# A change to a kernel

A Trainium2 kernel in raw Bass. Each change is traced through the code before it is run; then its result is given, and at the end why.

## The inputs

The reference program's inputs, by name, type and shape:

~~~text
x: float32 [4, 512, 512]
fside_BxS2xS2_0: float32 [4, 512, 512]
ctx_1024: float32 [4, 512, 256]
L0_attn_q_weight: float32 [512, 512]
L0_attn_k_weight: float32 [512, 512]
L0_attn_v_weight: float32 [512, 512]
L0_attn_o_weight: float32 [512, 512]
L0_attn_q_bias: float32 [512]
L0_attn_k_bias: float32 [512]
L0_attn_v_bias: float32 [512]
L0_attn_o_bias: float32 [512]
L0_ffn_router_w: float32 [8, 512]
L0_ffn_w1: float32 [2048, 512]
L0_ffn_b1: float32 [2048]
L0_ffn_w2: float32 [512, 2048]
L0_ffn_b2: float32 [512]
~~~

## The kernel

This version passes the check below. Parts that the changes do not touch are left out, as marked.

~~~python
from contextlib import ExitStack
import concourse.bass as bass
from concourse import mybir
F32, BF16, F16, U32 = mybir.dt.float32, mybir.dt.bfloat16, mybir.dt.float16, mybir.dt.uint32
ALU, ACT, AX = mybir.AluOpType, mybir.ActivationFunctionType, mybir.AxisListType
RMAX = bass.bass_isa.ReduceOp.max
P = 128
B, S, D = 4, 512, 512
T = B * S
NT = T // P
CT = D // P
HEADS, DH = 32, 16
CHUNK = 64
NC = T // CHUNK
# ... lines 15 to 19 left out
ROUND = 12582912.0
# ... lines 21 to 31 left out
RING = 4
MROW = 48
Q_PARTS = (0, 0, 1)
K_PARTS = (0, 1, 0)
LOW = 64
# ... lines 37 to 46 left out
def decoder_kernel(nc, x, fside, ctxw, wq, wk, wv, wo, wt, brows, router, w1, b1, w2, b2, out):
    ctx = ExitStack()
    with ctx:
# ... lines 50 to 60 left out
        QTF = slab[2][:, 0:4096].bitcast(BF16)
        XF = [slab[3][:, 1024 * n:1024 * n + 1024] for n in range(1, 4)]
# ... lines 63 to 70 left out
        SWI = slab[3][:, 6144:7680].rearrange("p (m d) -> p m d", d=D)
        CBP = slab[3][:, 0:768].bitcast(BF16).rearrange("p (m d) -> p m d", d=D)
        DGO, SWIO = slab[4][:, 4352:4864], slab[4][:, 4864:5376]
        CBPO = slab[4][:, 4096:4352].bitcast(BF16)
        QP = slab[2][:, 4096:6144].bitcast(F16).rearrange("p (r h q) -> p r h q", r=RING, h=2)
# ... lines 76 to 80 left out
        def tiles(n, lo, width, dt=F32):
# ... lines 82 to 126 left out
        ROWS_A = (B - 1) * NG * GH
        WOT = sb("WOT", [P, CT, D])
        HB = sb("HB", [P, 4, D])
        SWV, SWO = sb("SWV", [P, D]), sb("SWO", [P, D])
# ... lines 131 to 137 left out
        ve, rstd, half = sb("ve", [P, NT]), sb("rstd", [P, NT]), sb("half", [P, NT])
        sw, swi, wamax = sb("sw", [P, 4, CT]), sb("swi", [P, 4, CT]), sb("wamax", [P, CT])
# ... lines 140 to 144 left out
        tm, tmaxb, s0, s0i = sb("tm", [P, NC]), sb("tmaxb", [P, NC]), sb("s0", [P, NC]), sb("s0i", [P, NC])
        s0col = sb("s0col", [P, NT])
        AQ = sb("AQ", [P, 2, CT, NC])
# ... lines 148 to 152 left out
        MT = SWV[0:32, 0:128].bitcast(F16).rearrange("p (a q) -> p a q", a=2)
        rnd = sb("rnd", [P, 4])
        below = rnd[:, 2:4]
        bound, bounds, qk_scale = sb("bound", [P, 4]), sb("bounds", [P, 4]), sb("qk_scale", [P, 4])
# ... lines 157 to 211 left out
        PS = ctx.enter_context(nc.psum_tensor("PS", [P, 8, 512], F32))
        WTRB = PS[:, 4:6, :].rearrange("p a b -> p (a b)").bitcast(BF16).rearrange("p (i o) -> p i o", i=CT)
        QKS = [dram(f"{n}_split", [3, NI, 2 * DH, 2, S], F16) for n in "qk"]
# ... lines 215 to 218 left out
        BCN = B * CT * (S // CHUNK)
        def bc(ap):
            return ap.unsqueeze(2).broadcast_to([P, ap.shape[1], CHUNK])
        def by_chain(ap):
            return ap.rearrange("p (a b t) -> p a b t", a=2, b=2)
        def by_chunk(ap):
            return ap.rearrange("p (n k) -> p n k", k=CHUNK)
# ... lines 226 to 231 stand in the diff
        x_in = [sem(f"x_in{b}") for b in range(B)]
        w_in = [sem(f"w_in{m}") for m in range(4)]
        b_in, wt_in, dgi_ready, hot_ready, swi_ready, swi_out = (
            sem(n) for n in ("b_in", "wt_in", "dgi_ready", "hot_ready", "swi_ready", "swi_out"))
        hot_mm, dgo_ready = sem("hot_mm"), sem("dgo_ready")
        dve_own, pool_own = sem("dve_own"), sem("pool_own")
        consts = sem("consts")
# ... lines 239 to 242 left out
        tm_ready, tmax_ready, qs_ready, q_dve, q_act, q_step = (
            sem(n) for n in ("tm_ready", "tmax_ready", "qs_ready", "q_dve", "q_act", "q_step"))
        cbt_ready, dg_ready, swrow_ready, cb_ready, cbp_ready, ab_ready = (
            sem(n) for n in ("cbt_ready", "dg_ready", "swrow_ready", "cb_ready", "cbp_ready", "ab_ready"))
        qk_mm, qk_scaled, qk_h, qk_l = (sem(n) for n in ("qk_mm", "qk_scaled", "qk_h", "qk_l"))
        bound_ready, bounds_ready, scale_ready, kp_ready, identh_ready = (
            sem(n) for n in ("bound_ready", "bounds_ready", "scale_ready", "kp_ready", "identh_ready"))
        split_out = [sem(f"split_out{r}") for r in range(3)]
        v_mm, v_scaled = sem("v_mm"), sem("v_scaled")
        qk_in = [sem(f"qk_in{r}") for r in range(RING)]
        s_ready, s_free, ms_ready, mt_ready, mt_copied = (
            sem(n) for n in ("s_ready", "s_free", "ms_ready", "mt_ready", "mt_copied"))
        mrow_in = [sem("mrow_in0"), sem("mrow_in1")]
# ... lines 256 to 263 left out
        l_xabs, l_wabs, l_h2, l_max, l_maxt, l_ratio, l_root, l_roots, l_row, l_xs, l_scale, l_xscaled, l_scaled, l_xq, l_wq, l_qt, l_rowt, l_out = (
            sem("l_" + n) for n in ("xabs", "wabs", "h2", "max", "maxt", "ratio", "root", "roots", "row", "xs", "scale", "xscaled", "scaled", "xq", "wq", "qt",
# ... lines 266 to 279 left out
        def steps(eng, body):
            for i in range(RING):
                body(i, i)
            with eng.Fori(1, NI // RING - 1) as n:
                for r in range(RING):
                    body(n * RING + r, r)
            for i in range(NI - RING, NI):
                body(i, i % RING)
# ... lines 288 to 296 left out
            return STBANK[st_turn(t) % 3]
        NORM_BANKS = (0, 1, 2, 3, 0, 1, 2, 3) + STBANK + (0, 1, 2, 3, STBANK[0])
        SPREADS = {1: 1, 2: 1, 3: 1, 5: 1, 6: 1, 7: 1}
        def norm_banks(k):
            return 4 if k < 3 else 2
        def norm_bank(k, n):
# ... lines 303 to 312 stand in the diff
        def exists(j):
            return not isinstance(j, int) or 0 <= j < NI
        def pairs(i, lo=0, hi=8):
            for n in range(lo, hi):
                ahead, x = 1 + (n + FIRST) // 8, (n + FIRST) % 8
                if exists(i + ahead):
                    yield i + ahead, ahead, x, n
        def wait(eng, semaphore, value):
            if not isinstance(value, int) or value > 0:
                eng.wait_ge(semaphore, value)
        block = ctx.enter_context(nc.Block())
        @block.sync
        def _(sp):
            weights = (wq, wk, wv, wo)
            def load_w(m):
                sp.dma_start(WR[:, m % 2], weights[m].rearrange("(o p) d -> p o d", p=P)).then_inc(w_in[m], 16)
            def load_x(b):
                sp.dma_start(X[:, 4 * b:4 * b + 4], x[b].rearrange("(t p) d -> p t d", p=P)).then_inc(x_in[b], 16)
# ... lines 331 to 336 left out
            sp.dma_start(brow[:, :], brows).then_inc(b_in, 16)
            for m in (2, 3):
                sp.wait_ge(wi_ready, m - 1)
                load_w(m)
            for m in range(4):
                sp.dma_start(WT3[:, m] if m < 3 else WOT[:, :, :], wt[m].rearrange("(i p) o -> p i o", p=P)).then_inc(wt_in, 16)
            def load_qk(i, r):
                for a in range(2):
                    for m, dst in enumerate((QP, KP)):
                        src = QKS[m][:, bass.ds(i, 1), DH * a:DH * a + DH].rearrange("s i j h q -> j (s i) (h q)")
                        sp.dma_start(dst[LOW * a:LOW * a + MROW, r].rearrange("p h q -> p (h q)"),
                                     src).then_inc(qk_in[r], 16)
            def store_split(u):
                sp.wait_ge(qk_l, u + 1)
                half, m, o = u // 8, u % 2, u % 8 // 2
# ... lines 352 to 359 stand in the diff
                    sp.wait_ge(split_out[1], 48)
                    load_qk(0, 0)
                    load_qk(1, 1)
                if u == 7:
                    sp.wait_ge(split_out[2], 48)
                    sp.wait_ge(split_out[0], 48 * 2)
# ... lines 366 to 376 stand in the diff
                for h in range(GH):
                    p0 = 64 * (r % 2) + DH * h
                    dst = CTX[p0:p0 + DH, g] if isinstance(i, int) else slab[1][p0:p0 + DH, bass.ds((i - r % 2) * (S // 2), S)]
                    sp.dma_start(dst, CXS[32 * h:32 * h + DH, r % 2]).then_inc(cx_out[r % 2], 16)
                sp.dma_start(DEN[bass.ds(i * GH, GH)], CXS[DH:P:32, r % 2]).then_inc(cx_out[r % 2], 16)
            def body(i, r):
                if exists(i + 3):
                    wait(sp, st_ready, 16 * i)
                    load_qk(i + 3, (r + 3) % RING)
                if exists(i + 1):
                    send_maxima(i + 1, r + 1)
                if not (isinstance(i, int) and i == 0):
# ... lines 389 to 395 stand in the diff
                sp.wait_ge(c, 5 * 16 * (NI // 2))
            sp.dma_start(DENS[ROWS_A:P], DEN[ROWS_A:P]).then_inc(den_in[1], 16)
            sp.wait_ge(pv_done, KB * NI)
            for n in range(LSTEPS):
                if n >= 4:
                    sp.wait_ge(l_wq, n - 3)
                src = (fside, ctxw)[layer(n)][batch(n)]
                sp.dma_start(LW[chain(n)][layer(n)], src.rearrange("(o p) d -> p o d", p=P)).then_inc(lw_in[n % 4], 16)
            sp.wait_ge(l_wmax, LSTEPS)
            sp.dma_start(RWRAW[0:E], router).then_inc(rw_in, 16)
            sp.dma_start(b1col[:, :], b1.rearrange("(j p) -> p j", p=P), allow_slow_non_contiguous=True).then_inc(b12_in, 16)
            sp.dma_start(b2row, b2.unsqueeze(0).broadcast_to([P, D])).then_inc(b12_in, 16)
            sp.wait_ge(x2_done, 3)
            sp.dma_start(WRAW1, w1.rearrange("(c p) f -> p c f", p=P)).then_inc(w1_in, 16)
            for k, b in enumerate((0, 2, 1, 3)):
                sp.wait_ge(x2_done, k + 1)
                sp.dma_start(out[b].rearrange("(t p) d -> p t d", p=P), X[:, 4 * b:4 * b + 4]).then_inc(x2_out, 16)
            sp.wait_ge(logit_mm, B)
            sp.dma_start(WRAW2, w2.rearrange("(j p) o -> p j o", p=P)).then_inc(w2_in, 16)
            sp.wait_ge(y_out, 16 * ST)
        @block.gpsimd
        def _(pool):
# ... lines 418 to 421 left out
            own(nc.gpsimd.memset(half[:, :], -0.5))
            nc.gpsimd.memset(ones[:, :], 1.0).then_inc(consts, 1)
            own(nc.gpsimd.memset(rnd[:, 0:1], ROUND))
            nc.gpsimd.memset(rnd[:, 1:2], -ROUND).then_inc(consts, 1)
            def diagonal(dst, scale, signal):
                nc.gpsimd.tensor_tensor(dst.rearrange("p (o q) -> p o q", q=P),
                                        identf[:, :].unsqueeze(1).broadcast_to([P, CT, P]),
                                        scale.unsqueeze(2).broadcast_to([P, CT, P]), ALU.mult).then_inc(signal, 1)
            def weight_diagonals(m):
                pool.wait_ge(sw_ready, m + 1)
                diagonal(DGI[:, m], swi[:, m], dgi_ready)
                if m == 3:
                    diagonal(DGS[:, 0], sw[:, m], dg_ready)
# ... lines 435 to 437 left out
            def inv_std(lo, hi, k):
                pool.wait_ge(ve_ready, k)
                r, v, h = (by_chain(a[:, :])[:, :, lo:hi] for a in (rstd, ve, half))
# ... lines 441 to 456 left out
            for u in range(NT):
                pool.wait_ge(qk_h, u + 1)
                nc.gpsimd.tensor_tensor(SPLIT[:, u % 3, 1], XF[u % 3], SPLIT[:, u % 3, 0], ALU.subtract).then_inc(qk_l, 1)
            pool.wait_ge(v_scaled, NT)
            own(nc.gpsimd.memset(VST[:, :, :, :, DH:32], 1.0))
            def body(i, r):
                wait(pool, pv_done, KB * (i - 1))
# ... lines 464 to 467 left out
                if isinstance(i, int) and i in (EARLY, EARLY + 1):
                    n = 64 * (i - EARLY)
                    nc.gpsimd.tensor_copy(SPREAD.rearrange("p (r j) -> p r j", j=DH)[:, n:n + 64],
                                          identf[:, n:n + 64].unsqueeze(2).broadcast_to([P, 64, DH])).then_inc(consts, 1)
# ... lines 472 to 487 left out
            def inv_std_of(b, k):
                pool.wait_ge(ve_ready, k)
                t = slice(KB * b, KB * b + KB)
                nc.gpsimd.tensor_tensor(rstd[:, t], ve[:, t], half[:, t], ALU.pow).then_inc(rstd_ready, 1)
# ... lines 492 to 519 left out
            def root_of_norm(k):
                pool.wait_ge(f_sum, k + 1)
                nc.gpsimd.tensor_tensor(froot[:, k:k + 1], froot[:, k:k + 1], half[:, 0:1], ALU.pow).then_inc(f_top, 1)
# ... lines 523 to 536 left out
        def _(dve):
# ... lines 538 to 540 left out
            def weight(m):
                dve.wait_ge(w_in[m], 16)
                own(nc.vector.tensor_reduce(wamax[:, :], WR[:, m % 2], AX.X, ALU.max, apply_absolute_value=True))
                own(nc.vector.tensor_scalar(sw[:, m], wamax[:, :], 1.0 / QMAX, 1e-9, ALU.mult, ALU.max))
                nc.vector.reciprocal(swi[:, m], sw[:, m]).then_inc(sw_ready, 1)
            def statistics(lo, hi):
                for t in range(lo, hi):
                    ins = nc.vector.bn_stats(stats[:, t], X[:, t])
                own(ins)
            def moments(lo, hi):
                for t in range(NT):
                    if lo <= t // KB % 2 < hi:
                        ins = nc.vector.bn_aggr(mv[:, t], stats[:, t])
                own(ins)
                nc.vector.tensor_scalar(by_chain(ve[:, :])[:, :, lo:hi], by_chain(mv[:, :, 1])[:, :, lo:hi], LN_EPS, None,
                                        ALU.add).then_inc(ve_ready, 1)
            def moments_of(b):
# ... lines 558 to 560 left out
                nc.vector.tensor_scalar(ve[:, KB * b:KB * b + KB], mv[:, KB * b:KB * b + KB, 1], LN_EPS, None,
                                        ALU.add).then_inc(ve_ready, 1)
            def normal_rows(k, tiles, first=0):
                for n, t in enumerate(tiles, first):
                    if n >= 4:
                        dve.wait_ge(rows_tr, NT * (k - 1) + n - 3)
                    nc.vector.tensor_scalar(HB[:, n % 4], X[:, t], mv[:, t, 0:1], rstd[:, t:t + 1],
                                            ALU.subtract, ALU.mult).then_inc(rows_ready, 1)
            def extremes(b):
                lo, hi = b * BCN // B, (b + 1) * BCN // B
                _, v = quantised(lo, hi)
                nc.vector.tensor_reduce(small["mx"][:, lo:hi], v, AX.X, ALU.max)
                own(nc.vector.tensor_reduce(small["mn"][:, lo:hi], v, AX.X, ALU.min))
            def bound_of_scores():
                dve.wait_ge(b_in, 16)
                own(nc.vector.memset(bound[:, :], 0.0))
                own(nc.vector.tensor_reduce(bound[:, 0:2], sw[:, 0:2], AX.X, ALU.max))
                own(nc.vector.tensor_reduce(qk_scale[0:4, 0:1], brow[:, :], AX.X, ALU.max, apply_absolute_value=True))
                nc.vector.tensor_scalar(bound[0:4, 2:4], identf[0:4, 0:2], qk_scale[0:4, 0:1], None,
                                        ALU.mult).then_inc(bound_ready, 1)
            def scales_of_scores():
                dve.wait_ge(bounds_ready, 1)
                own(nc.vector.scalar_tensor_tensor(bounds[:, 0:2], bounds[:, 0:2], QK_BOUND, bounds[:, 2:4], ALU.mult, ALU.add))
                nc.vector.scalar_tensor_tensor(qk_scale[:, 2:3], bounds[:, 0:1], QK_TOP ** -2.0, bounds[:, 1:2], ALU.mult,
                                               ALU.mult).then_inc(scale_ready, 1)
                own(nc.vector.reciprocal(bounds[:, 2:4], bounds[:, 0:2]))
                own(nc.vector.tensor_scalar(qk_scale[:, 0:2], bounds[:, 2:4], QK_TOP, None, ALU.mult))
            def chunk_bias_parts(k, ps, scale, part, first=0):
                y = CBY[:, first:first + part.shape[1]]
                dve.wait_ge(cb_ready, k)
                own(nc.vector.tensor_tensor(y, ps, scale, ALU.mult))
                for g in range(2):
                    own(nc.vector.tensor_copy(part, y))
                    ins = nc.vector.scalar_tensor_tensor(part if g else y, part, below[:, g:g + 1], y, ALU.mult, ALU.add)
# ... lines 595 to 600 stand in the diff
                own(nc.vector.tensor_tensor(flat["sc"], flat["mx"], flat["mn"], ALU.add))
                own(nc.vector.tensor_scalar(flat["cbias"], flat["sc"], 0.5, None, ALU.mult))
                own(nc.vector.tensor_tensor(flat["mx"], flat["mx"], flat["cbias"], ALU.subtract))
                own(nc.vector.tensor_tensor(flat["mn"], flat["cbias"], flat["mn"], ALU.subtract))
                own(nc.vector.tensor_tensor(flat["cmax"], flat["mx"], flat["mn"], ALU.max))
                nc.vector.tensor_reduce(tm[:, :].rearrange("p (b n) -> p b n", b=B),
                                        s["cmax"][:, :].rearrange("p (b c n) -> p b n c", b=B, c=CT), AX.X,
# ... lines 608 to 612 left out
                def each_tile(ap):
                    return ap[:, :].rearrange("p (b n) -> p b n", b=B).unsqueeze(2).broadcast_to([P, B, CT, NC // B])
# ... lines 615 to 621 left out
                for j in range(7):
# ... lines 623 to 625 left out
                    own(nc.vector.scalar_tensor_tensor(flat["pw"], flat[now], 1.0, flat["pw"], ALU.add, ALU.mult))
                own(nc.vector.tensor_scalar(s0[:, :], tmaxb[:, :], 1.0 / QMAX, None, ALU.mult))
                own(nc.vector.tensor_tensor(four(s["sc"]), four(s["pw"]), each_tile(s0), ALU.mult))
                own(nc.vector.tensor_scalar(flat["sc"], flat["sc"], 1e-9, None, ALU.max))
                own(nc.vector.reciprocal(flat["inv"], flat["sc"]))
                own(nc.vector.tensor_scalar(s0[:, :], s0[:, :], 1e-9, None, ALU.max))
                own(nc.vector.reciprocal(s0i[:, :], s0[:, :]))
                own(nc.vector.tensor_tensor(flat["mn"].rearrange("p (c b n) -> p c b n", b=B, c=CT), over_channels(s["cbias"]),
                                            s0i[:, :].rearrange("p (b n) -> p b n", b=B).unsqueeze(1).broadcast_to(
                                                [P, CT, B, NC // B]), ALU.mult))
                nc.vector.tensor_copy(CBX[k - 1].rearrange("p c (b g n) -> p (c b) g n", b=B, g=4),
                                      flat["mn"].rearrange("p (c n) -> p c n", n=NC // B).unsqueeze(2).broadcast_to(
                                          [P, CT * B, 4, NC // B]))
                for n, m in enumerate(((0, 1, 2), (3,))[k - 1]):
                    ins = nc.vector.tensor_scalar(pick[n].rearrange("p (b g n) -> p b g n", b=B, g=4),
                                                  s0i[0:4, :].rearrange("p (b n) -> p b n", b=B).unsqueeze(2).broadcast_to(
                                                      [4, B, 4, NC // B]), identf[0:4, m:m + 1], None, ALU.mult)
                ins.then_inc(cbt_ready, 1)
# ... lines 644 to 662 stand in the diff
            dve.wait_ge(hot_mm, 2)
            nc.vector.tensor_copy(hot[:, :], PS[:, 7, :]).then_inc(hot_ready, 1)
            nc.vector.tensor_copy(below[:, :], PS[:, 6, 0:2]).then_inc(hot_ready, 1)
            for b in range(B):
                dve.wait_ge(x_in[b], 16)
                statistics(KB * b, KB * b + KB)
                if b < 2:
                    weight(b)
            bound_of_scores()
            moments(0, 2)
            dve.wait_ge(rstd_ready, 1)
            normal_rows(1, range(NT))
            weight(2)
            weight(3)
            for b in range(B):
                dve.wait_ge(rows_out, KB * (b + 1))
                extremes(b)
            def bias_parts():
                dve.wait_ge(swi_out, 1)
# ... lines 682 to 694 stand in the diff
                nc.vector.tensor_reduce(NM[:, ring].rearrange("p (a x) -> p a x", a=2)[:, :, x], PS[:, bank:bank + 2, :], AX.X,
                                        ALU.max, negate=True).then_inc(s_free, 1)
                if x == 7:
                    dve.wait_ge(s_free, 8 * j + 8)
                    nm = NM[:, ring].rearrange("p (a x) -> p a x", a=2)
                    wait(dve, mt_ready, j)
                    nc.vector.tensor_scalar(MS_PARTS[:, 0], nm, 1.0 / ROW_UNIT, None, ALU.mult).then_inc(ms_ready, 1)
                    dve.wait_ge(ms_ready, 2 * j + 1)
                    nc.vector.scalar_tensor_tensor(MS_PARTS[:, 1], nm, 1.0 / ROW_UNIT, MS_PARTS[:, 0], ALU.mult,
                                                   ALU.subtract).then_inc(ms_ready, 1)
            def turned_maxima(j, ring, bank):
                dve.wait_ge(mt_ready, j + 1)
# ... lines 707 to 726 stand in the diff
                    if n == TURN_STEP and exists(i + 1):
                        turned_maxima(i + 1, (r + 1) % RING, STBANK[TURN % 3])
                if isinstance(i, int) and i == NI - 2:
                    turned_maxima(i + 1, (r + 1) % RING, STBANK[TURN % 3])
            steps(dve, maxima)
            for n in range(B * CT):
                if n == 0:
# ... lines 734 to 739 left out
                nc.vector.scalar_tensor_tensor(CTX[:, n], CTX[:, n], sw[:, 2, n % CT:n % CT + 1], PS[:, NORM_BANKS[n]],
# ... lines 741 to 744 left out
            def bias_parts():
                dve.wait_ge(swi_out, 3)
                chunk_bias_parts(2, PS[:, 7:8], SWIO.unsqueeze(1), CBPO.unsqueeze(1))
            quantise(2, bias_parts)
            def residual(t):
                dve.wait_ge(o_scaled, t + 1)
                nc.vector.tensor_tensor(X[:, t], X[:, t], HB[:, t % 4], ALU.add).then_inc(x1_done, 1)
# ... lines 752 to 765 left out
            def second_norm(n):
                dve.wait_ge(rstd_ready, 2 + n // 4)
                for t in range(4 * batch(n), 4 * batch(n) + 4):
                    nc.vector.tensor_scalar(H2[:, t], X[:, t], mv[:, t, 0:1], rstd[:, t:t + 1], ALU.subtract,
# ... lines 770 to 865 left out
            nc.vector.tensor_reduce(same, identf[:, :].rearrange("p (k e) -> p e k", e=E), AX.X, ALU.add).then_inc(same_ready, 1)
# ... lines 867 to 898 left out
            nc.vector.tensor_tensor(LG, LG, mxl.unsqueeze(2).broadcast_to([P, NT, E]), ALU.subtract).then_inc(lg_ready, 1)
# ... lines 900 to 948 left out
            nc.vector.tensor_scalar(src, SMETA[:, :, 0], -1.0, 0.0, ALU.add, ALU.max).then_inc(sid_ready, 1)
            own(nc.vector.tensor_reduce(SMETA[:, :, 1:4], slot[:, :, 2:RECORD].rearrange("p t (g k) -> p t g k", k=3), AX.X, ALU.add))
            own(nc.vector.tensor_scalar(cnt[:, 0:ST], SMETA[:, :, 0], 0.0, float(T + 1), ALU.is_equal, ALU.mult))
            nc.vector.scalar_tensor_tensor(sid, SMETA[:, :, 0], -1.0, cnt[:, 0:ST], ALU.add, ALU.add).then_inc(sid_ready, 1)
# ... lines 953 to 963 left out
            def low(k):
                raw, hi, lo = piece(k)
                dve.wait_ge(wt_out, k + 1)
                nc.vector.scalar_tensor_tensor(lo, raw, fw[:, k // 4:k // 4 + 1], hi, ALU.mult, ALU.subtract).then_inc(wt_lo, 1)
            low(0)
            low(1)
            def low_rows(t):
                dve.wait_ge(rows_out, 2 * NT + t + 1)
                nc.vector.tensor_tensor(XGT[:, 1, :, P * t:P * t + P], PS[:, 6 + t % 2].rearrange("p (c q) -> p c q", c=CT),
                                        XGT[:, 0, :, P * t:P * t + P], ALU.subtract).then_inc(x_lo, 1)
            for t in range(ST):
                dve.wait_ge(xg_in[t], 16)
                dve.wait_ge(rows_tr, 2 * NT + t - 3)
                nc.vector.tensor_scalar(HB[:, t % 4], XG[:, t], SMETA[:, t, 2:3], SMETA[:, t, 3:4],
                                        ALU.subtract, ALU.mult).then_inc(rows_ready, 1)
# ... lines 979 to 992 left out
            for n in range(2 * FT):
                h, j = n // FT, n % FT
                dve.wait_ge(gelu_out, n + 1)
                nc.vector.scalar_tensor_tensor(HID[h][:, 1, j], HB[:, n % 4], fhid, HID[h][:, 0, j], ALU.mult,
                                               ALU.subtract).then_inc(hid_lo, 1)
                if n in (6, 8, 10, 12):
                    low(n // 2 + 1)
            for t in range(ST):
                dve.wait_ge(f2_mm, t + 1)
                own(nc.vector.scalar_tensor_tensor(YR[:, t % 2], PS[:, 4 + t % 2], fback2, b2row, ALU.mult, ALU.add))
                nc.vector.scalar_tensor_tensor(XG[:, t], YR[:, t % 2], SMETA[:, t, 1:2], XG[:, t], ALU.mult,
                                               ALU.add).then_inc(y_ready, 1)
        @block.tensor
        def _(pe):
# ... lines 1007 to 1017 left out
            nc.tensor.matmul(PS[:, 7, :].rearrange("p (j c) -> p j c", c=CHUNK),
                             COMB,
                             identb[0:8, 0:8].unsqueeze(2).broadcast_to([8, 8, CHUNK]), start=True,
# ... lines 1021 to 1048 left out
            def chunk_bias(k, first, banks):
                pe.wait_ge(cbt_ready, k)
                for n, bank in enumerate(banks):
                    m = first + n
                    for i in range(CT):
                        nc.tensor.matmul(PS[:, bank, :], CBX[k - 1][:, i], WT3[:, m, i] if m < 3 else WOT[:, i],
                                         start=i == 0, stop=False)
                    ins = nc.tensor.matmul(PS[:, bank, :], pick[n], brow[:, :], start=False, stop=True)
                ins.then_inc(cb_ready, 1)
            pe.wait_ge(swi_out, 1)
            pe.wait_ge(wt_in, 64)
            pe.wait_ge(b_in, 16)
            chunk_bias(1, 0, (5, 6, 7))
            pe.wait_ge(hot_ready, 2)
            pe.wait_ge(q_dve, 1)
            def score_pair(j, x, ring, bank):
                if x == 0:
                    pe.wait_ge(qk_in[ring], j * (64 // RING) + (64 - 64 // RING * ring))
                p, t = x // 4, x % 4
                for a in range(2):
                    rows = slice(LOW * a, LOW * a + MROW)
                    ins = nc.tensor.matmul(PS[:, bank + a, :], QP[rows, ring, p, P * t:P * t + P], KP[rows, ring, p, :],
                                           start=True, stop=True)
                ins.then_inc(s_ready, 1)
            def turned_in(j, bank):
                pe.wait_ge(ms_ready, 2 * j + 2)
                nc.tensor.transpose(PS[0:32, bank, 0:64].bitcast(F16), MS, identh).then_inc(mt_ready, 1)
            def early_scores(n, j, x):
                wait(pe, s_free, n)
                score_pair(j, x, j, EARLY_BANK)
            def scores(i, r, lo, hi):
# ... lines 1080 to 1099 stand in the diff
                    b = 2 * half + q
# ... lines 1101 to 1112 stand in the diff
                    pe.wait_ge(v_scaled, u - 1)
# ... lines 1114 to 1124 stand in the diff
                wait(pe, probs, 16 * i + TURN - 2)
                turned_in(j, STBANK[TURN % 3])
            def st_bank_free(i, t):
                n = st_turn(t) - 3
                if n < 0:
                    wait(pe, probs, 16 * (i - 1) + (14, 15, 13)[n + 3] + 1)
                elif n != TURN:
                    pe.wait_ge(probs, 16 * i + (n if n < TURN else n - 1) + 1)
                elif exists(i + 1):
                    pe.wait_ge(mt_copied, i + 2)
                else:
                    pe.wait_ge(probs, 16 * i + n - 2)
            def context(i, r, k, half):
                if half == 0:
                    pe.wait_ge(probs, 16 * i + 2 * DONE[k] + 2)
                    if k == 0:
                        pe.wait_ge(vst_ready, i + 1)
                        wait(pe, cx_copied, i)
                cols = slice(S // 2 * half, S // 2 * half + S // 2)
                for h in range(GH):
                    ins = nc.tensor.matmul(PS[32 * h:32 * h + 32, 6, cols], VST[:, r % 2, k, h, :], PROB[:, k, h, cols],
                                           start=k == half == 0, stop=k == KB - 1, skip_group_check=True)
                if half:
                    ins.then_inc(pv_done, 1)
            def body(i, r):
                if isinstance(i, int) and i == NI - 1:
                    pe.wait_ge(s_free, 8 * NI)
                for s, (k, p) in enumerate(ORDER):
                    if s == 0:
                        pe.wait_ge(mrow_in[r % 2], 16 * (i - r % 2) + 32)
                    scores(i, r, s, s + 1)
                    for a in range(2):
                        st_bank_free(i, 2 * s + a)
                        rows = slice(LOW * a, LOW * a + MROW + 2)
                        nc.tensor.matmul(PS[:, st_bank(2 * s + a), :], KP[rows, r, p, P * k:P * k + P], QP[rows, r, p, :],
                                         start=True, stop=True).then_inc(st_ready, 1)
                    if s < 4 and not (isinstance(i, int) and i == 0):
                        context(i - 1, (r - 1) % RING, 2 + s // 2, s % 2)
# ... lines 1163 to 1166 left out
                    if isinstance(i, int) and i == NI - 1 and s in SPREADS:
                        n = sum(SPREADS[q] for q in SPREADS if q < s)
                        spread(n, n + SPREADS[s])
            def spread(lo, hi):
                for n in range(lo, hi):
                    early = n < ROWS_A * DH // P
                    if n == 0 or n == ROWS_A * DH // P:
                        pe.wait_ge(consts, 6)
                        pe.wait_ge(rd_ready, 1 if early else 2)
# ... lines 1176 to 1192 left out
            pe.wait_ge(q_dve, 3)
            for t in range(NT):
                if t == 8:
                    pe.wait_ge(q_dve, 4)
# ... lines 1197 to 1226 left out
            def turn(n, k):
                c = chain(n)
                ps = PS[:, 4 * c + 2 * (1 - k):4 * c + 2 * (1 - k) + 2].rearrange("p a b -> p (a b)").bitcast(BF16)
# ... lines 1230 to 1344 left out
        def _(act):
# ... lines 1346 to 1354 left out
            def round_weight(m):
# ... lines 1356 to 1358 left out
                for o in range(CT):
                    nc.scalar.activation(WTMP[:, o], WR[:, m % 2, o], ACT.Identity, bias=rnd[:, 0:1],
                                         scale=swi[:, m, o:o + 1]).then_inc(w_scaled, 1)
# ... lines 1362 to 1364 left out
                nc.scalar.activation(WI[:, m % 2], WTMP[:, :, :], ACT.Identity, bias=rnd[:, 1:2]).then_inc(wi_ready, 1)
            def quantise(k):
                lo, hi = Q_DVE, Q_DVE + Q_ACT
                a, _ = quantised(lo, hi)
                act.wait_ge(qs_ready, k)
                for bias, scale in ((small["ind"], None), (None, small["inv"])):
                    for q in range(lo, hi):
                        part, _ = quantised(q, q + 1)
                        nc.scalar.activation(part, part, ACT.Identity, bias=bias[:, q:q + 1] if bias else rnd[:, 0:1],
                                             scale=scale[:, q:q + 1] if scale else 1.0).then_inc(q_step, 1)
                    count_q[0] += hi - lo
                    act.wait_ge(q_step, count_q[0])
                nc.scalar.activation(a, a, ACT.Identity, bias=rnd[:, 1:2]).then_inc(q_step, 1)
                count_q[0] += 1
                act.wait_ge(q_step, count_q[0])
                for q in range(lo, hi):
                    part, _ = quantised(q, q + 1)
                    ins = nc.scalar.activation(QTF[:, CHUNK * q:CHUNK * q + CHUNK], part, ACT.Copy,
                                               scale=small["pws"][:, q:q + 1])
# ... lines 1384 to 1396 left out
            nc.scalar.activation(SWI, PS[:, 0:3], ACT.Copy).then_inc(swi_out, 1)
            act.wait_ge(swrow_ready, 1)
            nc.scalar.activation(SWO[:, :], PS[:, 4], ACT.Copy).then_inc(swi_out, 1)
            quantise(1)
            for u in range(NT):
                act.wait_ge(qk_scaled, u + 1)
                if u >= 3:
                    act.wait_ge(split_out[u % 3], 48 * (u // 3))
                nc.scalar.activation(SPLIT[:, u % 3, 0], XF[u % 3], ACT.Copy).then_inc(qk_h, 1)
                act.wait_ge(v_mm, u + 1)
                nc.scalar.activation(V[:, u // KB, :, u % KB], PS[:, 6 + u % 2].rearrange("p (g c) -> p g c", g=NG), ACT.Copy,
                                     scale=s0col[:, u:u + 1]).then_inc(v_scaled, 1)
            act.wait_ge(scale_ready, 1)
# ... lines 1410 to 1417 stand in the diff
                nc.scalar.activation(CXS[:, r % 2], PS[:, 6, :], ACT.Copy).then_inc(cx_copied, 1)
# ... lines 1419 to 1424 stand in the diff
                    nc.scalar.activation(PROB[:, k, 2 * a + p], PS[:, st_bank(t), :], ACT.Exp,
                                         scale=score_scale).then_inc(probs, 1)
                    if t == 7 and not (isinstance(i, int) and i == 0):
                        copy_context(i - 1, (r - 1) % RING)
            steps(act, body)
            copy_context(NI - 1, RING - 1)
            act.wait_ge(swi_ready, 4)
            nc.scalar.activation(SWIO, PS[:, 6, :], ACT.Copy).then_inc(swi_out, 1)
# ... lines 1433 to 1451 left out
            for n in range(LSTEPS):
# ... lines 1453 to 1460 left out
                for t in range(4):
                    nc.scalar.activation(LW[c][a][:, t], LW[c][a][:, t], ACT.Identity, bias=rnd[:, 0:1],
                                         scale=lin[c][:, 1, t:t + 1]).then_inc(l_scaled, 1)
                act.wait_ge(l_scaled, 4 * n + 4)
                nc.scalar.activation(LWQ[c][a], LW[c][a], ACT.Identity, bias=rnd[:, 1:2]).then_inc(l_wq, 1)
# ... lines 1466 to 1468 left out
                for t in range(4):
                    nc.scalar.activation(xi[:, t], xi[:, t], ACT.Identity, bias=rnd[:, 0:1],
                                         scale=lin[c][:, 0, t:t + 1]).then_inc(l_xscaled, 1)
                act.wait_ge(l_xscaled, 4 * n + 4)
                nc.scalar.activation(LXQ[c][a], xi, ACT.Identity, bias=rnd[:, 1:2]).then_inc(l_xq, 1)
                for k, dst in ((1, LWT), (0, LXT)):
                    ps = PS[:, 4 * c + 2 * (1 - k):4 * c + 2 * (1 - k) + 2].rearrange("p a b -> p (a b)").bitcast(BF16)
                    act.wait_ge(l_qt, 2 * n + 2 - k)
                    nc.scalar.activation(dst[c][a], ps[:, 0:4 * width(n)].rearrange("p (i t) -> p i t", t=S),
                                         ACT.Copy).then_inc(l_out, 1)
            nc.scalar.activation(spare, rnd[:, 0:1], ACT.Exp, scale=0.0).then_inc(lg_exp, 1)
# ... lines 1480 to 1488 left out
            for k in range(4):
                nc.scalar.activation(W1T[:, 0, :, D * k:D * k + D], WRAW1[:, :, D * k:D * k + D], ACT.Copy,
                                     scale=fw[:, 0:1]).then_inc(wt_out, 1)
# ... lines 1492 to 1500 left out
            for n in range(2 * FT):
# ... lines 1502 to 1508 left out
                nc.scalar.activation(HB[:, n % 4], PS[:, n % 4], ACT.Gelu, bias=b1col[:, j:j + 1],
                                     scale=fback1).then_inc(gelu_done, 1)
                act.wait_ge(gelu_done, n + 1)
                nc.scalar.activation(HID[h][:, 0, j], HB[:, n % 4], ACT.Copy, scale=fhid).then_inc(gelu_out, 1)
                if n in (1, 3, 5, 7):
                    k = n // 2
                    act.wait_ge(f_scales, 3)
                    nc.scalar.activation(W2T[:, 0, 4 * k:4 * k + 4], WRAW2[:, 4 * k:4 * k + 4], ACT.Copy,
                                         scale=fw[:, 1:2]).then_inc(wt_out, 1)
# ... lines 1518 to 1545 left out
~~~

## The check

Each version is built for the chip and then run in the instruction-level simulator with its race detector on. The run must end, and the outputs must be finite and agree with the reference within bounds. A version can fail by a data race, a semaphore race, a deadlock, NaN or inf, wrong values, a read of memory that it has not written, or a refusal by the build. The simulator fills memory that was never written with NaN and refuses most reads of bytes that still belong to an earlier tile. The race detector takes semaphore waits and drains, with what follows from them, as order. Queue order serves between TensorE's matmuls and transposes, except in the row-tile case below; on another engine it does not order a compute instruction's write after an earlier compute instruction's read, whatever the distance. It also counts as data races, when nothing orders them, two engines on one PSUM bank and 32-partition quadrant, reads included; two matmuls from different row tiles of one tiling mode into one bank and quadrant; and two Pool instructions in which different Q7 cores both read or both write the same 16 partitions, the cores being counted from each operand's start partition. A wait on an engine's compute instruction covers its earlier compute instructions. Most reads of SBUF or PSUM bytes last written under another tensor's name are refused, padding included.

## Change 1, to the kernel above

~~~diff
--- before.py
+++ after.py
@@ -226,6 +226,7 @@
         def over_channels(ap):
             return ap[:, :].rearrange("p (b c n) -> p c b n", b=B, c=CT)
         Q_HALF, Q_DVE, Q_ACT = 64, 100, 28
+        PASSES = ("bias", "scale", "round", "back")
         def quantised(lo, hi):
             a = slab[1][:, CHUNK * lo:CHUNK * hi]
             return a, by_chunk(a)
@@ -303,10 +304,10 @@
             return n % 4 if k == 2 else 8 - norm_banks(k) + n % norm_banks(k)
         def qk_banks(u):
             return 2 * (u % 2)
-        EARLY_BANK, TURN_BANK = 4, 7
+        EARLY_BANK, TURN_BANK = 4, 6
         EARLY_PAIRS = [(n // 8, n % 8) for n in range(8 + FIRST)]
-        PAIRS_AT = [0] * 5 + [1] * 6 + [2] * 4 + [1]
-        TURN_AT = 14
+        PAIRS_AT = [0] * 7 + [1] * 3 + [2] * 6
+        TURN_AT = 13
         def early_pairs(u):
             first = sum(PAIRS_AT[:u])
             return list(enumerate(EARLY_PAIRS))[first:first + PAIRS_AT[u]]
@@ -352,8 +353,15 @@
                 for slot, part in enumerate((Q_PARTS, K_PARTS)[m]):
                     sp.dma_start(QKS[m][slot].rearrange("(b g) x h q -> (g x h) b q", b=B)[P * o:P * o + P, 2 * half:2 * half + 2],
                                  SPLIT[:, u % 3, part].rearrange("p (b q) -> p b q", b=2)).then_inc(split_out[u % 3], 16)
+            def send_maxima(j, r):
+                wait(sp, mt_copied, j + 1)
+                for a in range(2):
+                    sp.dma_start(QP[LOW * a + MROW:LOW * a + MROW + 2, r % RING].rearrange("c h (t q) -> c (h t) q", t=4),
+                                 MT[16 * a:16 * a + 16, r % 2]).then_inc(mrow_in[r % 2], 16)
             for u in range(NT):
                 store_split(u)
+                if u == TURN_AT:
+                    send_maxima(0, 0)
                 if u == 2:
                     sp.wait_ge(kp_ready, 1)
                     sp.wait_ge(split_out[0], 48)
@@ -366,11 +374,6 @@
                     load_qk(2, 2)
             for r in range(3):
                 sp.wait_ge(split_out[r], 48 * len(range(r, NT, 3)))
-            def send_maxima(j, r):
-                wait(sp, mt_copied, j + 1)
-                for a in range(2):
-                    sp.dma_start(QP[LOW * a + MROW:LOW * a + MROW + 2, r % RING].rearrange("c h (t q) -> c (h t) q", t=4),
-                                 MT[16 * a:16 * a + 16, r % 2]).then_inc(mrow_in[r % 2], 16)
             def send_context(i, r):
                 sp.wait_ge(cx_copied, i + 1)
                 g = (i - r % 2) // 2 if isinstance(i, int) else (i - r % 2) * S
@@ -389,7 +392,6 @@
                     send_context(i - 1, (r - 1) % RING)
                 if isinstance(i, int) and i == EARLY:
                     sp.dma_start(DENS[0:ROWS_A], DEN[0:ROWS_A]).then_inc(den_in[0], 16)
-            send_maxima(0, 0)
             steps(sp, body)
             send_context(NI - 1, RING - 1)
             for c in cx_out:
@@ -595,6 +597,22 @@
                     if g == 0:
                         own(ins)
                 ins.then_inc(cbp_ready, 1)
+            def projection_scales():
+                for m in range(2):
+                    ins = nc.vector.tensor_tensor(AQ[:, m], s0[:, :].unsqueeze(1).broadcast_to([P, CT, NC]),
+                                                  sw[:, m].unsqueeze(2).broadcast_to([P, CT, NC]), ALU.mult)
+                own(ins)
+                nc.vector.tensor_scalar(AQ[:, 0], AQ[:, 0], qk_scale[:, 0:1], DH ** -0.5, ALU.mult, ALU.mult).then_inc(ab_ready, 1)
+                nc.vector.tensor_scalar(AQ[:, 1], AQ[:, 1], qk_scale[:, 1:2], None, ALU.mult).then_inc(ab_ready, 1)
+                dve.wait_ge(ab_ready, 2)
+            def scaled(u):
+                half, m, o = u // 8, u % 2, u % 8 // 2
+                dve.wait_ge(qk_mm, u + 1)
+                if u >= 3:
+                    dve.wait_ge(qk_l, u - 2)
+                ps = PS[:, qk_banks(u):qk_banks(u) + 2].rearrange("p a (n k) -> p (a n) k", k=CHUNK)
+                nc.vector.tensor_tensor(by_chunk(XF[u % 3]), ps, bc(AQ[:, m, o, 16 * half:16 * half + 16]),
+                                        ALU.mult).then_inc(qk_scaled, 1)
             def quantise(k, bias_parts):
                 s = small
                 flat = {n: s[n][:, :] for n in s}
@@ -644,19 +662,30 @@
                 own(nc.vector.tensor_scalar(flat["ind"], flat["cbias"], -1.0, None, ALU.mult))
                 nc.vector.tensor_tensor(four(s["pws"]), four(s["sc"]), each_tile(s0i), ALU.mult).then_inc(qs_ready, 1)
                 dve.wait_ge(qs_ready, k)
-                for lo, hi in ((0, Q_HALF), (Q_HALF, Q_DVE)):
+                def one_pass(kind, lo, hi):
                     part, v = quantised(lo, hi)
-                    own(nc.vector.tensor_tensor(v, v, bc(s["cbias"][:, lo:hi]), ALU.subtract))
-                    own(nc.vector.tensor_tensor(v, v, bc(s["inv"][:, lo:hi]), ALU.mult))
-                    own(nc.vector.tensor_scalar(part, part, ROUND, ROUND, ALU.add, ALU.subtract))
-                    nc.vector.tensor_tensor(by_chunk(QTF[:, CHUNK * lo:CHUNK * hi]), v, bc(s["pws"][:, lo:hi]),
-                                            ALU.mult).then_inc(q_dve, 1)
-                    if lo == 0:
-                        bias_parts()
+                    if kind == "bias":
+                        own(nc.vector.tensor_tensor(v, v, bc(s["cbias"][:, lo:hi]), ALU.subtract))
+                    if kind == "scale":
+                        own(nc.vector.tensor_tensor(v, v, bc(s["inv"][:, lo:hi]), ALU.mult))
+                    if kind == "round":
+                        own(nc.vector.tensor_scalar(part, part, ROUND, ROUND, ALU.add, ALU.subtract))
+                    if kind == "back":
+                        nc.vector.tensor_tensor(by_chunk(QTF[:, CHUNK * lo:CHUNK * hi]), v, bc(s["pws"][:, lo:hi]),
+                                                ALU.mult).then_inc(q_dve, 1)
+                for kind in PASSES:
+                    one_pass(kind, 0, Q_HALF)
+                bias_parts()
                 for u in range(2):
                     ins = nc.vector.tensor_copy(s0col[64 * u:64 * u + 64, :],
                                                 s0[64 * u:64 * u + 64, :].rearrange("p (t u) -> p u t", u=2)[:, u])
                     own(ins)
+                if k == 1:
+                    projection_scales()
+                for u, kind in enumerate(PASSES):
+                    if k == 1:
+                        scaled(u)
+                    one_pass(kind, Q_HALF, Q_DVE)
             own(nc.vector.tensor_copy(COMB.rearrange("p (t j) -> p t j", j=8), identb[0:8, 0:8].unsqueeze(1).broadcast_to([8, 16, 8])))
             own(nc.vector.tensor_copy(GROUP.rearrange("p (b g j) -> p b g j", b=4, g=4),
                                       identf[0:4, 0:4].unsqueeze(1).unsqueeze(3).broadcast_to([4, 4, 4, 8])))
@@ -682,13 +711,6 @@
                 chunk_bias_parts(1, PS[:, 5:7], SWI[:, 0:2], CBP[:, 0:2])
                 chunk_bias_parts(1, PS[:, 7:8], SWI[:, 2:3], CBP[:, 2:3], 2)
             quantise(1, bias_parts)
-            for m in range(2):
-                ins = nc.vector.tensor_tensor(AQ[:, m], s0[:, :].unsqueeze(1).broadcast_to([P, CT, NC]),
-                                              sw[:, m].unsqueeze(2).broadcast_to([P, CT, NC]), ALU.mult)
-            own(ins)
-            nc.vector.tensor_scalar(AQ[:, 0], AQ[:, 0], qk_scale[:, 0:1], DH ** -0.5, ALU.mult, ALU.mult).then_inc(ab_ready, 1)
-            nc.vector.tensor_scalar(AQ[:, 1], AQ[:, 1], qk_scale[:, 1:2], None, ALU.mult).then_inc(ab_ready, 1)
-            dve.wait_ge(ab_ready, 2)
             nc.vector.tensor_copy(identh, identf[:, :]).then_inc(identh_ready, 1)
             def maxima_of_pair(j, x, ring, bank):
                 dve.wait_ge(s_ready, 8 * j + x + 1)
@@ -707,20 +729,15 @@
                 wait(dve, mrow_in[ring % 2], 16 * (j - ring % 2))
                 nc.vector.tensor_copy(MT[:, ring % 2], PS[0:32, bank, 0:64].bitcast(F16)).then_inc(mt_copied, 1)
             for u in range(NT):
-                half, m, o = u // 8, u % 2, u % 8 // 2
+                if u >= len(PASSES):
+                    scaled(u)
                 early = early_pairs(u)
                 for _, (j, x) in early[:1]:
                     maxima_of_pair(j, x, j, EARLY_BANK)
-                dve.wait_ge(qk_mm, u + 1)
-                if u >= 3:
-                    dve.wait_ge(qk_l, u - 2)
-                ps = PS[:, qk_banks(u):qk_banks(u) + 2].rearrange("p a (n k) -> p (a n) k", k=CHUNK)
-                nc.vector.tensor_tensor(by_chunk(XF[u % 3]), ps, bc(AQ[:, m, o, 16 * half:16 * half + 16]),
-                                        ALU.mult).then_inc(qk_scaled, 1)
+                if u == TURN_AT:
+                    turned_maxima(0, 0, TURN_BANK)
                 for _, (j, x) in early[1:]:
                     maxima_of_pair(j, x, j, EARLY_BANK)
-                if u == TURN_AT:
-                    turned_maxima(0, 0, TURN_BANK)
             def maxima(i, r):
                 for j, ahead, x, n in pairs(i):
                     maxima_of_pair(j, x, (r + ahead) % RING, SBANKS[x % 2])
@@ -1080,20 +1097,19 @@
                 for j, ahead, x, n in pairs(i, lo, hi):
                     wait(pe, s_free, 8 * j + x - 1)
                     score_pair(j, x, (r + ahead) % RING, SBANKS[x % 2])
-            for u in range(NT):
+            def projected(u):
                 half, m, o = u // 8, u % 2, u % 8 // 2
                 if u == 8:
                     pe.wait_ge(q_dve, 2)
                     pe.wait_ge(q_act, 1)
-                early = early_pairs(u)
-                for n, (j, x) in early[:1]:
-                    early_scores(n, j, x)
                 if u >= 2:
                     pe.wait_ge(qk_scaled, u - 1)
                 for q in range(2):
                     for i in range(CT):
                         nc.tensor.matmul(PS[:, qk_banks(u) + q, :], WB[:, m, i, P * o:P * o + P], QT[:, 2 * half + q, i],
                                          start=i == 0, stop=False)
+            def projected_bias(u):
+                half, m, o = u // 8, u % 2, u % 8 // 2
                 if u == 0:
                     pe.wait_ge(cbp_ready, 1)
                 for q in range(2):
@@ -1101,12 +1117,7 @@
                     ins = nc.tensor.matmul(PS[:, qk_banks(u) + q, :], CBP[32 * b:32 * b + PARTS, m, P * o:P * o + P],
                                            hot[32 * b:32 * b + PARTS, :], start=False, stop=True)
                 ins.then_inc(qk_mm, 1)
-                for n, (j, x) in early[1:]:
-                    early_scores(n, j, x)
-                if u == TURN_AT:
-                    pe.wait_ge(identh_ready, 1)
-                    pe.wait_ge(v_scaled, u)
-                    turned_in(0, TURN_BANK)
+            def values(u):
                 if u == TURN_AT + 1:
                     pe.wait_ge(mt_copied, 1)
                 if u >= 2:
@@ -1114,11 +1125,33 @@
                 for i in range(CT):
                     nc.tensor.matmul(PS[:, 6 + u % 2, :], QT[:, u // 4, i, P * (u % 4):P * (u % 4) + P], WB[:, 2, i],
                                      start=i == 0, stop=False)
+            def values_bias(u):
                 r0, c0 = 32 * (u // KB), P * (u % KB)
                 if u == 0:
                     pe.wait_ge(cbp_ready, 2)
                 nc.tensor.matmul(PS[:, 6 + u % 2, :], hot[r0:r0 + PARTS, c0:c0 + P], CBP[r0:r0 + PARTS, 2], start=False,
                                  stop=True).then_inc(v_mm, 1)
+            for u in range(2):
+                projected(u)
+                values(u)
+            for u in range(2):
+                projected_bias(u)
+            for u in range(2):
+                values_bias(u)
+            for u in range(2, NT):
+                projected(u)
+                projected_bias(u)
+                early = early_pairs(u)
+                for n, (j, x) in early[:1]:
+                    early_scores(n, j, x)
+                if u == TURN_AT:
+                    pe.wait_ge(identh_ready, 1)
+                    pe.wait_ge(v_scaled, u)
+                    turned_in(0, TURN_BANK)
+                values(u)
+                values_bias(u)
+                for n, (j, x) in early[1:]:
+                    early_scores(n, j, x)
             pe.wait_ge(qk_scaled, NT)
             pe.wait_ge(v_scaled, NT)
             def turn_maxima_of(j, i):
@@ -1410,8 +1443,6 @@
             score_scale = act.alloc_register("score_scale")
             act.load(score_scale, qk_scale[0:1, 2:3].bitcast(mybir.dt.int32))
             act.wait_ge(qk_l, NT)
-            for r in range(3):
-                act.wait_ge(split_out[r], 48 * len(range(r, NT, 3)))
             def copy_context(i, r):
                 act.wait_ge(pv_done, KB * i + KB)
                 wait(act, cx_out[r % 2], 40 * (i - r % 2))
@@ -1419,6 +1450,9 @@
             def body(i, r):
                 for t in range(16):
                     (k, p), a = ORDER[t // 2], t % 2
+                    if isinstance(i, int) and i == 0 and t == 8:
+                        for q in range(3):
+                            act.wait_ge(split_out[q], 48 * len(range(q, NT, 3)))
                     act.wait_ge(st_ready, 16 * i + t + 1)
                     if p == a == 0:
                         wait(act, pv_done, KB * (i - 1) + k + 1)
~~~

### Trace

1. Hunks in order.
- PASSES: a new tuple of four pass names.
- Schedule constants: TURN_BANK 7 to 6, TURN_AT 14 to 13, and a new PAIRS_AT.
- SP: `send_maxima` is defined earlier and called at `u == TURN_AT` inside the store loop; the call before `steps` goes. Touches MT, QP rows 48..49 and 112..113, mrow_in, mt_copied.
- DVE helpers `projection_scales` and `scaled`: AQ, XF, PS banks 0..3, ab_ready, qk_mm, qk_l, qk_scaled.
- DVE `quantise`: first half, `bias_parts`, s0col, then for k == 1 the scales, and `scaled(0..3)` interleaved with the second half's passes.
- DVE main: the old AQ block goes; the loop calls `scaled` only from u = 4; `turned_maxima` moves ahead of `early[1:]`.
- PE: the projection loop is split into `projected`, `projected_bias`, `values`, `values_bias`; for u = 0, 1 the biases come after all four main groups. Touches banks 0..7 and, among others, q_dve, cbp_ready, qk_mm, v_mm.
- ACT: the three split_out waits move from before the steps to i == 0, t == 8.

2. PAIRS_AT: `[0] * 7 + [1] * 3 + [2] * 6` has 16 entries and sums to 3 + 12 = 15; the old list summed 6 + 8 + 1 = 15. So u = 7, 8, 9 take pairs 0, 1, 2; u = 10 takes 3, 4; u = 11 takes 5, 6; u = 12 takes 7, 8; u = 13 takes 9, 10; u = 15 takes 13, 14. The count agrees.

3. Are the eight maxima of j = 0 ready when the turn comes at u = 13? Pair 7, (0, 7), is `early[:1]` of u = 12 on both PE and DVE. DVE then gives ms_ready 1 and 2, and `turned_in(0, ...)` waits for 2. At u = 13 PE issues pair 9 after `wait(pe, s_free, 9)`; pair 8's reduction belongs to DVE's u = 12, so it comes. DVE reduces pair 9, then waits mt_ready 1, which PE supplies without needing pair 10. No cycle here.

4. Is bank 6 free for the turn? `values(12)` uses bank 6 + 12 % 2 = 6. PE waits `v_scaled, u` = 13, which covers ACT's reads for u = 0..12. `values(13)` goes to bank 7. `values(14)` returns to bank 6 behind `pe.wait_ge(mt_copied, 1)`. The bank change is consistent with TURN_AT.

5. SP at u = 13: `store_split(13)` waits qk_l 14, which needs qk_scaled 14, and `scaled(13)` precedes `turned_maxima` on DVE. Then SP waits mt_copied 1. Could ACT be stuck behind stores 14 and 15? To reach v_scaled 13, ACT needs at u = 12 only `split_out[0]` at 48 * 4, from stores 0, 3, 6, 9. Those precede u = 13 on SP, so there is no deadlock. PE's wait for mrow_in[0] at 32 is met by the two DMAs of `send_maxima`.

6. Early `scaled(0..3)` inside `quantise(1)`. `scaled(3)` waits qk_l 1, which needs ACT's SPLIT copy for u = 0 and Pool's subtract; ACT gets there after its own `quantise(1)`, with no wait on DVE's second half in the printed lines. On PE, u = 2 and 3 have half = 0 and QT batch 0, so `q_dve, 2` is not needed until u = 8. `bias_parts()` precedes these calls, so cbp_ready is already counted. AQ is written and waited for by `ab_ready, 2` first. This closes.

7. ACT's waits. Stores 13, 14 and 15 may now still read SPLIT while ACT writes PROB for t = 0..7, because mrow_in no longer follows SP's waits for all stores. The placement of SPLIT and PROB is in left-out lines, so whether the two share bytes cannot be settled. The loop variable is `q`, so `r` is not overwritten.

8. The PE prologue. The new order is projected(0), values(0), projected(1), values(1), then the biases. Who last used banks 6 and 7? PE's `chunk_bias(1, 0, (5, 6, 7))` writes the chunk biases there, and DVE reads them in `bias_parts`: `chunk_bias_parts(1, PS[:, 5:7], ...)` and `chunk_bias_parts(1, PS[:, 7:8], ..., 2)`, each through `own(nc.vector.tensor_tensor(y, ps, scale, ALU.mult))`. DVE's announcement that the reads are finished is `ins.then_inc(cbp_ready, 1)`.

9. Old order: projected main of u = 0 into banks 0 and 1, then `pe.wait_ge(cbp_ready, 1)`, then values of u = 0 into bank 6, then `pe.wait_ge(cbp_ready, 2)`, then at u = 1 bank 7. Both chunk-bias banks were released before the overwrite. New order: `values(0)` runs
`nc.tensor.matmul(PS[:, 6 + u % 2, :], QT[...], WB[:, 2, i], start=i == 0, ...)` for u = 0. Waits ahead of it on PE: swi_out 1, wt_in, b_in, cbt_ready, hot_ready 2, q_dve 1. In `projected(0)` neither `u == 8` nor `u >= 2` holds; in `values(0)` neither `u == TURN_AT + 1` nor `u >= 2` holds. The cbp_ready waits sit in `projected_bias` and `values_bias`, which come after `values(1)`.

10. Could `q_dve, 1` order it? In `quantise`, `one_pass("back", 0, 64)` increments q_dve, and only then comes `bias_parts()`. So q_dve 1 is raised before DVE's read of banks 5 and 6, and says nothing about its completion. hot_ready 2 is older still: it covers DVE's reads of PS[:, 7] and PS[:, 6, 0:2] for the hot tables, before the statistics. No printed wait on PE follows the chunk-bias reads.

11. Consequence: after q_dve 1, PE runs eight matmuls into banks 0 and 1 and then overwrites bank 6, while DVE waits swi_out and cb_ready and reads PS[:, 5:7]. `values(1)` does the same to bank 7, whose DVE read comes later still, after the whole first `chunk_bias_parts` call with its chain of `own` steps. The PSUM page of the Trainium skill says that a TensorE write and a VectorE access on one bank and quadrant at once is a collision and that it must be semaphore-guarded; here nothing guards it. If the matmul lands first, DVE also takes partial value sums for chunk biases, so the numbers would be wrong too.

12. Weighing: the missing cbp_ready wait ahead of `values(0)` and `values(1)` is unordered on every schedule, a write against a read of banks 6 and 7. The SPLIT against PROB question stays open behind unseen lines and comes later. Wrong values would be a result of the same fault, and the race detector meets the pair first. The forecast is a data race in PSUM between PE's value matmuls and DVE's chunk-bias reads.

Verdict before the run: it fails with a data race (chance of passing: 4 in 100).

### Result

The version failed with a data race.

~~~text
PsumBankConflict: PSUM bank conflict (core 0): PE WRITE(PS) and the earlier DVE READ(PS) both use PSUM bank 6, partitions 0-31, and nothing orders them: the earlier instruction is DVE instruction #122 and engine PE is only synchronized with DVE instructions through #121.
Prior Instruction I-1114 : DVE TensorTensor wait:S[cb_ready]>=1 out=[dt.float32@HB_set:[[2048, 128], [1, 1024]]] in=[dt.float32@PS_set+2560:[[4096, 128], [1, 1024]], dt.float32@slab3_set+6144:[[8192, 128], [1, 1024]]] op=AluOpType.mult  update:S[dve_own]++1
Current Instruction I-2802 :  PE Matmult out=[dt.float32@PS_set+3072:[[4096, 128], [1, 512]]] in=[dt.bfloat16@WB_set+4096:[[8192, 128], [1, 512]], dt.bfloat16@slab2_set:[[16384, 128], [1, 128]]] start_tensor_calc=True stop_tensor_calc=False tile_size=(128, 128) tile_position=(0, 0) 
~~~

## Trying a fix

Steps 8 to 11 found it: I-1114, DVE #122, reads PS+2560, banks 5 and 6, and I-2802 is the `values(0)` matmul into bank 6; PE knows DVE only through #121. `values(0)` needs `cbp_ready` 1 first, `values(1)` needs 2 for bank 7.

~~~diff
--- before.py
+++ after.py
@@ -1134,4 +1134,6 @@
             for u in range(2):
                 projected(u)
+            for u in range(2):
+                pe.wait_ge(cbp_ready, u + 1)
                 values(u)
             for u in range(2):
~~~

Each `cbp_ready` count follows the bank reads of its call, so banks 6 and 7 are released before PE writes them. Both projections still run ahead of the bias parts. No cycle arises: `bias_parts()` finishes before DVE reaches `scaled(0)`. What remains is a second fault behind left-out lines: SPLIT against PROB, or XF and SPLIT against bytes that the second half of `quantise(1)` still uses. That keeps the chance moderate. Chance of passing: 72 in 100.

The patched version failed with a data race.

~~~text
PsumBankConflict: PSUM bank conflict (core 0): PE WRITE(PS) and the earlier DVE READ(PS) both use PSUM bank 4, partitions 0-31, and nothing orders them: the earlier instruction is DVE instruction #176 and engine PE is only synchronized with DVE instructions through #175. Two engines may not access one 2048-byte PSUM bank within the same 32-partition quadrant at the same time, reads included and whether or not their bytes overlap (here partitions 0-127 on DVE and 0-127 on PE): the bank is one single-ported RAM per partition and the hardware does not arbitrate. On trn2 the NEFF runs to completion and NRT reports TRAINIUM_NC_ERROR_TYPE_PSUM_COLLISION (NRT_EXEC_COMPLETED_WITH_ERR, code 1004), a colliding read can return corrupted data and a colliding Activation or DVE write is mostly dropped; measured for every pairing of a PE write, an Activation read or write and a DVE read or write in one block, clean across quadrants and across banks. Order the two with a semaphore wait, or put them on different banks. (neuron-cc's scheduler fences such pairs, in a pass concourse does not run; Tile s
~~~

### A second try, on top of the first

The first fault is gone; another that it hid now shows. The message is cut before it names instructions; counting from #122, DVE #175 and #176 are likely the reductions of early pairs 13 and 14, reading banks 4 and 5. `[2] * 6` puts both at u = 15, and the DVE loop now runs `scaled(15)` ahead of them, so `qk_scaled` at NT covers neither. Before, pair 14 was reduced ahead of that increment. With FIRST at 7 (15 early pairs), PE's first `scores` waits `s_free` 8 + 7 - 1 = 14, through pair 13 only. `st_bank_free` at i = 0 waits on nothing for the first three turns, and an ST bank is likely 4. PE needs `s_free` 15 before the steps; waiting after the projection loop releases both banks and leaves the new schedule whole.

~~~diff
--- before.py
+++ after.py
@@ -1156,4 +1156,5 @@
                     early_scores(n, j, x)
             pe.wait_ge(qk_scaled, NT)
+            pe.wait_ge(s_free, len(EARLY_PAIRS))
             pe.wait_ge(v_scaled, NT)
             def turn_maxima_of(j, i):
~~~

Each early pair raises `s_free` once, so 15 means that pair 14 has been read out of banks 4 and 5 before any step begins. PE has already issued all 15 pairs, and later increments need scores issued after the wait, so neither a deadlock nor a semaphore race follows. A third fault could still lie in SPLIT against PROB, whose placement is in left-out lines; the moved ACT wait at t == 8 suggests that it was considered. Chance of passing: 77 in 100.

The patched version passed the check.

The pass bears out both waits as cures for PSUM accesses that a chip would meet too, though the patched version was not run on a chip. The value FIRST = 7 and bank 4 as an ST bank rested on left-out lines. Given up is part of an overlap: `values(0)` now waits for the first call of `chunk_bias_parts` and `values(1)` for both, and the first score pair, which needs `s_free` 14, waits for 15.

## Why change 1 failed

The rule, on the PSUM page of the Trainium skill: TensorE and VectorE accesses to one bank and quadrant must be ordered by a semaphore. Before the change, `pe.wait_ge(cbp_ready, 1)` stood ahead of the u = 0 values, and `cbp_ready` 2 ahead of bank 7.

The second fault falls under the same rule. A wait on an engine's compute instruction covers its compute instructions up to the increment that it counts, and no later read. While DVE reduced the last early pair ahead of the u = 15 scaling, PE's wait for `qk_scaled` at NT happened to release that pair's banks. With the scaling first, no wait of PE ahead of its next write to bank 4 covered the last reduction.

A chip is exposed too: the PSUM page reports `PSUM_COLLISION` and wrong reads for overlapping accesses, and a value matmul landing first replaces the chunk bias, as an early step matmul would replace scores not yet reduced.

The trace in hindsight. Steps 8 to 11 decided the first fault. The bank 7 pair in step 11 follows from the code but was not reported.

Step 2 counted the early pairs and found the total unchanged, but no step asked what releases the last pair's banks once two pairs fall at u = 15 and `scaled` goes before them. The second fault lay there, and in neither of the places that the first try named for it.

Step 6 is false in "half = 0 and QT batch 0": `projected` reads `QT[:, 2 * half + q, i]` for q = 0 and 1, so batches 0 and 1. Its conclusion stands, since the first 64 of 128 chunks cover both.

Step 7's SPLIT against PROB doubt rested on left-out placement; the patched version keeps the moved `split_out` waits and raised no race in the simulator, though the placement stays unseen.

To carry over. When a sequence is reordered, check for each moved instruction which semaphore wait released the PSUM banks involved: a wait inside a later bias step may have guarded matmuls that now run before it, and a wait on one semaphore may have covered another read only because that read came before the increment.
